# A change to a kernel

A Trainium2 kernel in raw Bass. Each change is traced through the code before it is run; then its result is given, and at the end why.

## The inputs

From the reference program:

~~~python
kernel_name = 'mk_seq_postln_d1_jaxref_r8_cdbf9e'
_drawn_inputs = setup_inputs
def setup_inputs(seed: int=0):
    np.random.seed(seed)
    _w = jnp.asarray
    def _L0_attn_setup():
        import jax, jax.numpy as jnp
        import numpy as np
        N_HEADS = 16
        HEAD_DIM = 64
        DIM = 128
        BATCH = 2
        SEQ = 256
        key = jax.random.key(seed)
        ks = jax.random.split(key, 6)
        hd = N_HEADS * HEAD_DIM
        scale_in = 1.0 / np.sqrt(DIM)
        scale_out = 1.0 / np.sqrt(hd)
        return {'x': jax.random.normal(ks[0], (BATCH, SEQ, DIM), dtype=jnp.float32), 'Wq': jax.random.normal(ks[1], (DIM, hd), dtype=jnp.float32) * scale_in, 'Wk': jax.random.normal(ks[2], (DIM, hd), dtype=jnp.float32) * scale_in, 'Wv': jax.random.normal(ks[3], (DIM, hd), dtype=jnp.float32) * scale_in, 'Wo': jax.random.normal(ks[4], (hd, DIM), dtype=jnp.float32) * scale_out, 'bo': jnp.zeros((DIM,), dtype=jnp.float32)}
    _L0_attn_in = _L0_attn_setup()
    def _L0_ffn_setup():
        import jax, jax.numpy as jnp
        import numpy as np
        TOP_K = 2
        key = jax.random.key(seed)
        k1, k2, k3, k4 = jax.random.split(key, 4)
        B, S, H, F, E = (2, 256, 128, 352, 8)
        hidden_states = jax.random.normal(k1, (B, S, H), dtype=jnp.float32)
        wqkv = jax.random.normal(k2, (3 * E, H), dtype=jnp.float32) * 0.02
        w1 = jax.random.normal(k3, (E, 2 * F, H), dtype=jnp.float32) * 0.02
        w2 = jax.random.normal(k4, (E, H, F), dtype=jnp.float32) * 0.02
        return {'hidden_states': hidden_states, 'wqkv': wqkv, 'w1': w1, 'w2': w2}
    _L0_ffn_in = _L0_ffn_setup()
    _d = {'L0_attn_x': _L0_attn_in['x'], 'L0_attn_Wq': _L0_attn_in['Wq'], 'L0_attn_Wk': _L0_attn_in['Wk'], 'L0_attn_Wv': _L0_attn_in['Wv'], 'L0_attn_Wo': _L0_attn_in['Wo'], 'L0_attn_bo': _L0_attn_in['bo'], 'L0_ffn_wqkv': _L0_ffn_in['wqkv'], 'L0_ffn_w1': _L0_ffn_in['w1'], 'L0_ffn_w2': _L0_ffn_in['w2']}
    _x0 = _d['L0_attn_x']
    _d['L0_attn_x'] = jax.random.normal(jax.random.fold_in(jax.random.key(seed), 1), (2, 1024, 128), dtype=_x0.dtype)
    del _x0
    return _d
def setup_inputs(seed=0):
    import zlib
    import numpy as np
    out = dict(_drawn_inputs(seed))
    spreads = {'L0_attn_bo': (0.0, 0.1)}
    factors = {'L0_ffn_wqkv': 8.0, 'L0_ffn_w1': 8.0, 'L0_ffn_w2': 8.0}
    for name, (base, spread) in spreads.items():
        noise = np.random.default_rng([zlib.crc32(name.encode()), seed]).standard_normal(out[name].shape)
        drawn = base * np.exp(spread * noise) if base else spread * noise
        out[name] = jnp.asarray(drawn.astype(out[name].dtype))
    for name, factor in factors.items():
        out[name] = (out[name] * factor).astype(out[name].dtype)
    return out
~~~

## The kernel

This version passes the check below. Parts that the changes do not touch are left out, as marked.

~~~python
from contextlib import ExitStack
import concourse.bass as bass
from concourse import mybir
ALU = mybir.AluOpType
ACT = mybir.ActivationFunctionType
AX = mybir.AxisListType
F32 = mybir.dt.float32
F32R = mybir.dt.float32r
F16 = mybir.dt.float16
I32 = mybir.dt.int32
P = 128
B, S, D = 2, 1024, 128
H, HD = 16, 64
E, F = 8, 352
T = B * S // P
TB = S // P
PAIRS = B * H // 2
VW = 2 * HD + 1
EPS = 1e-5
# ... lines 20 to 27 left out
CH = 8
PCH = 2 * CH
HALF = PAIRS // 2
LEAD_S = 3
LEAD_M = 14
PRO_MISC = 9
P1_TILE = 8
# ... lines 35 to 52 stand in the diff
ROW = D + 2
NOWHERE = 1 << 20
F_CHUNKS = [(0, 128), (128, 128), (256, 96)]
def jobs_of(pp):
    def has(kind, k):
        if kind == "project":
            return pp + 2 < PAIRS
        if kind == "maxima":
            return k == 1 or pp + 1 < PAIRS
        if kind == "values":
            return pp < HALF
        return pp > 0
    own = {slot: job for slot, job in JOBS.items() if has(*job)}
    own.update({slot: job for (pair, slot), job in FRONT_JOBS.items() if pair == pp})
    left = [(slot, *own[slot]) for slot in sorted(own)]
    return {slot: (kind, k, number) for number, (slot, kind, k) in enumerate(left)}
def first_job(pp):
    return PRO_MISC + sum(len(jobs_of(i)) for i in range(pp))
def projected(pp):
    return first_job(pp) + 1 + max(number for kind, _, number in jobs_of(pp).values() if kind == "project")
def value_tile(j):
    batch, j = divmod(j, 2 * TB)
    h, i = divmod(j, TB)
    return batch * TB + i, h
class Front:
    def __init__(self, nc, ctx, y, v):
        sb = lambda name, shape, dt: ctx.enter_context(nc.sbuf_tensor(name, shape, dt))
        sem = lambda name: ctx.enter_context(nc.semaphore(name))
# ... lines 81 to 86 left out
        self.prod = first_values[:, end:end + 2 * TB * E * E].bitcast(F32).rearrange("p (t e f) -> p t e f", e=E, f=E)
        end += 2 * TB * E * E
        self.pv = first_values[:, end:end + 2 * TB * E * E].bitcast(F32).rearrange("p (t e f) -> p t e f", e=E, f=E)
        self.stats = sb("stats", [P, T, 6], F32)
        self.mv = sb("mv", [P, T, 2], F32)
        self.rstd = sb("rstd", [P, T], F32)
        self.square = sb("square", [P, T], F32)
        self.shift = sb("shift", [P, T], F32)
        self.wg = sb("wg", [P, 3 * E], F32)
        self.mixed = sb("mixed", [P, TB, 3 * E], F32)
        self.g = sb("g", [P, 8, TB, E], F32)
        self.one = sb("one", [P, 5, TB], F32)
        self.rank = sb("rank", [P, E], F32)
        self.hot = sb("hot", [P, 2, TB, E], F32)
        self.chosen = sb("chosen", [P, PAD + TB, E], F32)
        self.cum = sb("cum", [P, 2, PAD + TB, E], F32)
        self.before = sb("before", [P, P], F32)
        self.ones = sb("ones", [P, P], F32)
        self.steps128 = sb("steps128", [P, TB], F32)
        self.block_no = sb("block_no", [P, NBB], F32)
        self.below = sb("below", [P, E, E], F32)
        self.ranked = sb("ranked", [P, TB * E + E], F32)
        self.over = sb("over", [P, E, TB], F32)
        self.tally = sb("tally", [P, 3, E], F32)
        self.summed = sb("summed", [P, E, E], F32)
        self.place = sb("place", [P, TB, E], F32)
        self.picked = sb("picked", [P, 2, TB, E], F32)
        self.where = sb("where", [P, 2, TB], F32)
        self.where_i = sb("where_i", [P, B, 2, TB], I32)
        self.passed = sb("passed", [1, NBB, E], F32)
# ... lines 117 to 130 stand in the diff
        nc.gpsimd.memset(f.ones[:], 1.0).then_inc(f.s_const, 1)
    if k == 1:
        pool.wait_ge(f.s_const, 1)
        nc.gpsimd.affine_select(out=f.before[:], in_=f.ones[:], compare_op=ALU.is_gt, fill=0.0, base=0,
                                pattern=[[1, P]], channel_multiplier=-1).then_inc(f.s_const, 1)
    if k == 2:
        nc.gpsimd.memset(f.below[:], 1.0).then_inc(f.s_const, 1)
    if k == 3:
        pool.wait_ge(f.s_const, 3)
        nc.gpsimd.affine_select(out=f.below[:], in_=f.below[:], compare_op=ALU.is_gt, fill=0.0, base=0,
                                pattern=[[1, E], [-1, E]], channel_multiplier=0).then_inc(f.s_const, 1)
    if k == 4:
        nc.gpsimd.iota(f.steps128[:], pattern=[[P, TB]], base=0, channel_multiplier=0,
                       allow_small_or_imprecise_dtypes=True).then_inc(f.s_const, 1)
    if k == 5:
        nc.gpsimd.iota(f.block_no[:], pattern=[[1, NBB]], base=0, channel_multiplier=0,
                       allow_small_or_imprecise_dtypes=True).then_inc(f.s_const, 1)
    if k == 6:
        nc.gpsimd.iota(f.rank[:], pattern=[[-1, E]], base=E, channel_multiplier=0,
                       allow_small_or_imprecise_dtypes=True).then_inc(f.s_const, 1)
    if k == 7:
        nc.gpsimd.memset(f.chosen[:, 0:PAD, :], 0.0).then_inc(f.s_const, 1)
    if k == 8:
        nc.gpsimd.memset(f.cum[:, :, 0:PAD, :], 0.0).then_inc(f.s_const, 1)
def row_ids(nc, f, b, done):
    for k in range(2):
        nc.gpsimd.iota(f.rows[b][:, k, :, D:D + 1].rearrange("p t c -> p (t c)").bitcast(I32), pattern=[[2 * P, TB]],
# ... lines 158 to 290 stand in the diff
    return mm
def front_rank(nc, f, out):
    nc.tensor.matmul(out[:, 0:TB * E], f.before[:], f.chosen[:, PAD:, :].rearrange("p t e -> p (t e)"),
                     start=True, stop=False)
    nc.tensor.matmul(out[:, 0:TB * E], f.ones[:], f.cum[:, 0, PAD - 1:PAD + TB - 1, :].rearrange("p t e -> p (t e)"),
# ... lines 296 to 302 stand in the diff
    f = mem["front"]
    with ExitStack() as ctx:
        sb = lambda name, shape, dt: ctx.enter_context(nc.sbuf_tensor(name, shape, dt))
        sem = lambda name: ctx.enter_context(nc.semaphore(name))
        bo = sb("bo", [P, D], F32)
# ... lines 308 to 332 left out
        sps = ctx.enter_context(nc.psum_tensor("sps", [P, 2, 1024], F32))
# ... lines 334 to 353 left out
        s_scores, s_maxmm, s_misc, s_pv = sem("s_scores"), sem("s_maxmm"), sem("s_misc"), sem("s_pv")
        s_exp, s_hi = sem("s_exp"), sem("s_hi")
        s_mx, s_used, s_oevac = sem("s_mx"), sem("s_used"), sem("s_oevac")
# ... lines 357 to 407 left out
        def _(pe):
            def scores(pp, a, c, n):
                par = pp % 2
                half, kk = divmod(c, CH // 2)
# ... lines 412 to 456 left out
            def turn_maxima(a, job, items):
                pe.wait_ge(s_mx, items)
                pe.wait_ge(s_used, job)
                nc.tensor.transpose(misc[0:TB, 0:P], mx[:, a, :], mem["ident"][:]).then_inc(s_misc, 1)
            def turn_output(par, half, job, units):
                pe.wait_ge(s_oevac, units)
                pe.wait_ge(s_used, job)
                for q in range(4):
                    mm = nc.tensor.transpose(misc[:, q * P:(q + 1) * P], mem["ao"][:, par, 4 * half + q, :],
# ... lines 466 to 472 stand in the diff
                mm.then_inc(s_misc, 1)
            def project_output(par, job, loads):
                pe.wait_ge(s_wo, loads)
                pe.wait_ge(s_used, job)
# ... lines 477 to 480 left out
            def values(pp, a, c, n):
                batch, it = divmod(pp, HALF)
                half, kk = divmod(c, CH // 2)
# ... lines 484 to 529 left out
            for pp in range(PAIRS):
                par = pp % 2
                jobs, job = jobs_of(pp), first_job(pp)
                for s in range(PCH):
# ... lines 534 to 540 left out
                    if s in jobs:
                        kind, k, number = jobs[s]
# ... lines 543 to 549 left out
                        if kind == "project":
                            pe.wait_ge(s_used, j)
                            project(pp + 2, k, misc[:]).then_inc(s_misc, 1)
                        if kind == "values":
                            pe.wait_ge(s_used, j)
                            values_of(value, misc[:]).then_inc(s_misc, 1)
                            value += 1
                        if kind == "turnx":
                            turn_tokens(k, j)
                        if kind == "mix":
                            pe.wait_ge(f.s_wg, 16)
                            pe.wait_ge(s_used, j)
# ... lines 562 to 568 stand in the diff
        def _(act):
            def exps(n):
# ... lines 571 to 574 left out
            def send_max(par, a, jobs, sent):
                act.wait_ge(s_used, jobs)
# ... lines 577 to 593 left out
            def early_high_values(j):
# ... lines 595 to 597 left out
                src = sps[:, j // 2 % 2, j % 2 * 512:(j % 2 + 1) * 512]
# ... lines 599 to 629 left out
            for pp in range(PAIRS):
                par = pp % 2
                jobs, job = jobs_of(pp), first_job(pp)
                for s in range(PCH):
                    kind, k, number = jobs.get(s - 1, (None, 0, 0))
# ... lines 635 to 638 left out
                    kind, k, number = jobs.get(s, (None, 0, 0))
# ... lines 640 to 650 left out
        def _(pool):
            def low_parts(n):
                pool.wait_ge(s_exp, n + 1)
                nc.gpsimd.tensor_tensor(pl[:, n % 4, :], p32[:, n % 4, :], ph[:, n % 4, :],
                                        ALU.subtract).then_inc(s_subp, 1)
# ... lines 656 to 667 left out
            def early_low_values(j):
                t, h = value_tile(j)
                rows = v[:, t, h * H // 2:(h + 1) * H // 2, :]
# ... lines 671 to 675 left out
            nc.gpsimd.tensor_scalar(w32[:], w_raw[2], scales[:, 3:4], None, ALU.mult).then_inc(s_wv32, 1)
            pool.wait_ge(s_whi, 3)
            pool.wait_ge(s_wv32, 1)
            nc.gpsimd.tensor_tensor(w_lo[:, 2, :], w32[:], w_hi[:, 2, :], ALU.subtract).then_inc(s_wvlo, 1)
            for j in range(PRO_V):
                early_low_values(j)
                if j < FRONT_CONSTANTS:
                    front_constant(nc, pool, f, j)
                if j == FRONT_CONSTANTS:
                    row_ids(nc, f, 0, mem["s_ids"])
            pool.wait_ge(s_x, 16)
# ... lines 687 to 694 stand in the diff
                pp, i = divmod(item, PCH)
                dve.wait_ge(s_maxmm, item + 1)
                nc.vector.tensor_reduce(mx[:, i // TB, i % TB:i % TB + 1], mps[:], AX.X, ALU.max).then_inc(s_mx, 1)
            def low_values(j):
                t, h = value_tile(j)
                rows = v[:, t, h * H // 2:(h + 1) * H // 2, :]
                dve.wait_ge(s_vhi, j + 1)
                nc.vector.scalar_tensor_tensor(
                    out=rows[:, :, HD + 1:VW], in0=misc[:].rearrange("p (h c) -> p h c", c=HD), scalar=V_UNIT,
                    in1=rows[:, :, 0:HD], op0=ALU.mult, op1=ALU.subtract)\
                    .then_inc(s_used, 1)
# ... lines 706 to 717 left out
            def add_output(pp, half, job):
                dve.wait_ge(s_misc, job + 1)
                tiles = slice(pp // HALF * TB + 4 * half, pp // HALF * TB + 4 * half + 4)
# ... lines 721 to 783 left out
            for pp in range(PAIRS):
                par = pp % 2
                jobs, job = jobs_of(pp), first_job(pp)
                for s in range(PCH):
# ... lines 788 to 791 left out
                    kind, k, number = jobs.get(s - 1, (None, 0, 0)) if s else late
# ... lines 793 to 801 left out
                    if kind == "add" and s not in jobs:
                        add_output(pp - 1, k, job + number)
                    if kind == "project":
                        rest_of_piece(k, 4 * pp + 9 + k)
                    if kind == "values" and not (s == 0 and s in jobs):
                        low_values(value)
# ... lines 808 to 815 stand in the diff
def mixture(nc, io, mem):
    f = mem["front"]
    YB = 16
    FINAL = NBB + 8
    PARTS = 8 + REFINED
    with ExitStack() as ctx:
        sb = lambda name, shape, dt: ctx.enter_context(nc.sbuf_tensor(name, shape, dt))
        sem = lambda name: ctx.enter_context(nc.semaphore(name))
# ... lines 824 to 838 left out
        back = sb("back", [P, T, 2, D], F32)
        bank = ctx.enter_context(nc.psum_tensor("bank", [P, 8, 512], F32))
# ... lines 841 to 845 left out
        heT_bank, y_bank, rank_bank = bank[:, 4, 0:3 * P], bank[:, 5, 0:D], bank[:, 3, 0:TB * E + E]
# ... lines 847 to 857 left out
        s_ready, s_final, s_out = sem("s_ready"), sem("s_final"), sem("s_out")
# ... lines 859 to 894 left out
        def _(pe):
            for half in range(2):
                for q in range(4):
                    tr = nc.tensor.transpose(bank[:, half, q * P:(q + 1) * P], mem["ao"][:, 1, 4 * half + q, :],
                                             mem["ident"][:])
                tr.then_inc(s_ao, 1)
            for half in range(2):
                pe.wait_ge(s_aoT, half + 1)
                for q in range(4):
                    mm = nc.tensor.matmul(bank[:, 3 + half, q * D:(q + 1) * D], aoT[:, half, q * P:(q + 1) * P],
# ... lines 905 to 911 stand in the diff
            pe.wait_ge(f.s_wg, 16)
            for half in range(2):
# ... lines 914 to 920 stand in the diff
                if i >= 2:
                    pe.wait_ge(s_xlo, i - 1)
                nc.tensor.transpose(x_of(i), xb[:, i % NBB, 0:D], mem["ident"][:]).then_inc(s_xt, 1)
# ... lines 924 to 941 left out
            def down(i, owner_of):
# ... lines 943 to 945 left out
                for c, (off, n) in enumerate(F_CHUNKS):
                    w = w2[0:n, bass.ds(owner_of, 1), c, :].rearrange("p e d -> p (e d)")
# ... lines 948 to 954 stand in the diff
            pe.wait_ge(s_w2, 16 * 2 * E)
            owners = {}
            for i in range(B * NBB + 2):
                if i < B * NBB:
                    owners[i] = pe.value_load(f.owner_i[0:1, i:i + 1], min_val=0, max_val=E - 1)
                    hidden(i, owners[i])
# ... lines 961 to 1017 left out
        def _(pool):
            def send_rows(b):
                for t in range(TB):
                    for slot in range(2):
                        nc.gpsimd.indirect_dma_start(
# ... lines 1023 to 1034 stand in the diff
                nc.gpsimd.indirect_dma_start(
                    io["home"][:, :], bass.IndirectOffsetOnAxis(xb[:, i % NBB, D:D + 1].bitcast(I32), 0),
                    yb[:, i % YB, :], None, bounds_check=2 * T * P - 1, oob_is_err=False).then_inc(s_gone[i % NBB], 16)
        @block.vector
        def _(dve):
# ... lines 1040 to 1051 stand in the diff
            part("statistics", 1)
# ... lines 1053 to 1061 stand in the diff
            low_weights(0)
            low_weights(1)
            dve.wait_ge(s_mixed, 1)
            part("multiply")
# ... lines 1066 to 1086 stand in the diff
                dve.wait_ge(s_xhi, i + 1)
                nc.vector.tensor_tensor(x_lo[:, i % 2, :], x_of(i), x_hi[:, i % 2, :], ALU.subtract).then_inc(s_xlo, 1)
            def gated(i):
# ... lines 1090 to 1092 left out
                nc.vector.tensor_tensor(he[:, i % 2, :], silu[:, i % 2, :], g_of(i), ALU.mult).then_inc(s_he, 1)
            def take_hidden(i):
                dve.wait_ge(s_het, i + 1)
                if i >= 2:
# ... lines 1097 to 1117 stand in the diff
                if i >= 1:
                    take_hidden(i - 1)
                if i < B * NBB:
                    gated(i)
                if i + 2 < B * NBB:
# ... lines 1123 to 1127 left out
def bass_transformer_layer_moe(nc, x, xT, Wq, Wk, Wv, Wo, bo, wqkvT, w1T, w2T, out):
    io = dict(x=x, xT=xT, Wq=Wq, Wk=Wk, Wv=Wv, Wo=Wo, bo=bo, wqkvT=wqkvT, w1T=w1T, w2T=w2T, out=out)
    io["sorted"] = nc.dram_tensor("sorted", [B * NBB * P, ROW], F32, kind="Internal").ap()
    io["home"] = nc.dram_tensor("home", [2 * T * P, D], F32, kind="Internal").ap()
    with ExitStack() as ctx:
        sb = lambda name, shape, dt: ctx.enter_context(nc.sbuf_tensor(name, shape, dt))
        mem = {
            "pad": sb("pad", [P, ROW], F32),
            "s_padded": ctx.enter_context(nc.semaphore("s_padded")),
# ... lines 1137 to 1142 left out
            "s_ids": ctx.enter_context(nc.semaphore("s_ids")),
# ... lines 1144 to 1148 left out
def kernel(L0_attn_x, L0_attn_Wq, L0_attn_Wk, L0_attn_Wv, L0_attn_Wo, L0_attn_bo, L0_ffn_wqkv, L0_ffn_w1, L0_ffn_w2):
# ... lines 1150 to 1153 left out
    ins = {
# ... lines 1155 to 1171 left out
~~~

## The check

Each version is built for the chip and then run in the instruction-level simulator with its race detector on. The run must end, and the outputs must be finite and agree with the reference within bounds. A version can fail by a data race, a semaphore race, a deadlock, NaN or inf, wrong values, a read of memory that it has not written, or a refusal by the build. The simulator fills memory that was never written with NaN and refuses most reads of bytes that still belong to an earlier tile.

## Change 1, to the kernel above

~~~diff
--- before.py
+++ after.py
@@ -35,18 +35,25 @@
 PRO_V = T
 JOBS = {0: ("values", 0), 1: ("maxima", 1), 2: ("project", 0), 4: ("project", 1), 6: ("project", 2), 8: ("project", 3),
         10: ("maxima", 0), 11: ("turn", 0), 12: ("add", 0), 13: ("turn", 1), 14: ("add", 1), 15: ("values", 1)}
-FRONT_JOBS = {(10, 15): ("turnx", 0), (11, 15): ("turnx", 1), (12, 15): ("mix", 0), (14, 6): ("rank", 0)}
-FRONT_VECTOR = {(9, 0): ("statistics", 0), (9, 1): ("statistics", 1), (9, 2): ("statistics", 2), (9, 6): ("spread", 0),
-                (9, 10): ("spread", 1), (9, 11): ("root", 0), (9, 14): ("root", 1),
-                (10, 0): ("root", 2), (10, 1): ("root", 3), (10, 2): ("apply", 0), (10, 6): ("apply", 1),
-                (10, 10): ("apply", 2), (10, 11): ("rows", 0), (10, 14): ("rows", 1), (11, 1): ("rows", 2),
-                (11, 6): ("rows", 3),
-                (13, 1): ("multiply", 0), (13, 2): ("top", 0), (13, 6): ("subtract", 0),
-                (13, 10): ("values", 0), (13, 11): ("sums", 0), (13, 14): ("sums", 1), (14, 0): ("logits", 0),
-                (14, 1): ("choose", 0), (14, 2): ("choose", 1), (14, 3): ("choose", 2), (14, 5): ("count", 0),
-                (14, 9): ("weights", 0), (14, 10): ("weights", 1), (14, 11): ("places", 0), (14, 14): ("places", 1),
-                (15, 0): ("places", 2), (15, 1): ("owners", 0), (15, 2): ("owners", 1)}
-FRONT_SCALAR = {(13, 8): "products", (14, 2): "logits"}
+FRONT_JOBS = {(10, 15): ("turnx", 0), (11, 15): ("turnx", 1), (12, 15): ("mix", 0), (14, 15): ("rank", 0)}
+FRONT_WORK = (("vector", 9, 0, "statistics", 0), ("vector", 9, 1, "statistics", 1), ("vector", 9, 2, "statistics", 2),
+              ("vector", 9, 6, "spread", 0), ("vector", 9, 10, "spread", 1),
+              ("pool", 9, 14, "widen", 0), ("vector", 9, 14, "halve", 0),
+              ("pool", 10, 1, "root", 0), ("pool", 10, 1, "root", 1), ("pool", 10, 2, "root", 2), ("pool", 10, 3, "root", 3),
+              ("pool", 10, 4, "apply", 0), ("pool", 10, 5, "apply", 1), ("pool", 10, 6, "apply", 2), ("pool", 10, 7, "apply", 3),
+              ("pool", 10, 8, "rows", 0), ("pool", 10, 10, "rows", 1), ("pool", 10, 12, "rows", 2), ("pool", 10, 14, "rows", 3),
+              ("pool", 13, 4, "multiply", 0), ("vector", 13, 6, "top", 0), ("pool", 13, 10, "subtract", 0),
+              ("vector", 13, 10, "sums", 0), ("vector", 13, 11, "invert", 0), ("pool", 13, 12, "values", 0),
+              ("vector", 13, 14, "sums", 1), ("pool", 14, 2, "ratio", 0), ("vector", 14, 1, "best", 0),
+              ("pool", 14, 5, "margin", 0), ("pool", 14, 5, "match", 0), ("vector", 14, 5, "first", 0),
+              ("pool", 14, 9, "match", 1), ("vector", 14, 8, "second", 0), ("pool", 14, 12, "match", 2),
+              ("vector", 14, 11, "first", 1), ("pool", 14, 15, "match", 3), ("pool", 14, 15, "count", 0),
+              ("pool", 15, 0, "share", 0), ("vector", 15, 1, "total", 0), ("pool", 15, 4, "share", 1),
+              ("vector", 15, 4, "weight", 0), ("pool", 15, 5, "over", 0), ("vector", 15, 5, "tally", 0),
+              ("pool", 15, 8, "summed", 0), ("vector", 15, 7, "tally", 1), ("pool", 15, 11, "place", 0),
+              ("vector", 15, 10, "where", 0), ("pool", 15, 14, "where", 1), ("pool", 15, 14, "passed", 0),
+              ("vector", 15, 13, "owner", 0), ("pool", 15, 15, "owner", 1))
+FRONT_SCALAR = {(13, 9): "products", (14, 4): "logits"}
 PIECES = ((0, 3), (3, 6), (6, 8))
 PAD = 4
 NBB = T + E - 1
@@ -117,14 +124,27 @@
         self.owner = sb("owner", [1, NBB], F32)
         self.owner_i = sb("owner_i", [1, B * NBB], I32)
         self.rows = [sb("rows0", [P, 2, TB, ROW], F32)]
-        self.s_chain, self.s_wg, self.s_w1, self.s_const = sem("s_chain"), sem("s_wg"), sem("s_w1"), sem("s_const")
-        self.s_normed, self.s_shift, self.s_gexp = sem("s_normed"), sem("s_shift"), sem("s_gexp")
-        self.s_cum, self.s_where, self.s_owner = sem("s_cum"), sem("s_where"), sem("s_owner")
-        self.steps = 0
-    def then(self, dve, ins):
-        self.steps += 1
-        ins.then_inc(self.s_chain, 1)
-        dve.wait_ge(self.s_chain, self.steps)
+        self.s_wg, self.s_w1, self.s_const, self.s_gexp = sem("s_wg"), sem("s_w1"), sem("s_const"), sem("s_gexp")
+        self.s_chain = {"vector": sem("s_vector_chain"), "pool": sem("s_pool_chain")}
+        self.s_part = [{"vector": sem("s_vector_part"), "pool": sem("s_pool_part")}, {"vector": sem("s_late_part")}]
+        self.steps = {"vector": 0, "pool": 0}
+    def then(self, engine, name, ins):
+        self.steps[name] += 1
+        ins.then_inc(self.s_chain[name], 1)
+        engine.wait_ge(self.s_chain[name], self.steps[name])
+    def number(self, kind, k):
+        return [work[3:] for work in FRONT_WORK].index((kind, k))
+    def parts_before(self, b, name, number):
+        return sum(b == 1 or work[0] == name for work in FRONT_WORK[:number])
+    def wait_before(self, engine, b, number):
+        for name, done in self.s_part[b].items():
+            before = self.parts_before(b, name, number)
+            if before:
+                engine.wait_ge(done, before)
+    def wait_part(self, engine, b, kind, k):
+        number = self.number(kind, k)
+        name = FRONT_WORK[number][0] if b == 0 else "vector"
+        engine.wait_ge(self.s_part[b][name], self.parts_before(b, name, number + 1))
 FRONT_CONSTANTS = 9
 def front_constant(nc, pool, f, k):
     if k == 0:
@@ -158,133 +178,152 @@
                        base=2 * S * b + k, channel_multiplier=2).then_inc(done, 1)
 HALF_ONE = 0x5F3759DF
 REFINED = 3
-def root_of(nc, dve, f, tiles, step):
+def root_of(nc, unit, then, f, tiles, step):
     variance, root, square = f.mv[:, tiles, 1], f.rstd[:, tiles], f.square[:, tiles]
     if step == 0:
-        f.then(dve, nc.vector.tensor_scalar(variance, variance, EPS, None, ALU.add))
-        f.then(dve, nc.vector.tensor_scalar(square.bitcast(I32), f.mv[:].bitcast(I32)[:, tiles, 1], 1, None,
-                                            ALU.logical_shift_right))
-        f.then(dve, nc.vector.tensor_scalar(root.bitcast(I32), square.bitcast(I32), -1.0, float(HALF_ONE), ALU.mult,
-                                            ALU.add))
-    if step > 0:
-        f.then(dve, nc.vector.tensor_tensor(square, root, root, ALU.mult))
-        f.then(dve, nc.vector.scalar_tensor_tensor(out=square, in0=square, scalar=-0.5, in1=variance, op0=ALU.mult,
-                                                   op1=ALU.mult))
-        f.then(dve, nc.vector.scalar_tensor_tensor(out=root, in0=square, scalar=1.5, in1=root, op0=ALU.add,
-                                                   op1=ALU.mult))
-def shift_of(nc, f, tiles):
-    return nc.vector.scalar_tensor_tensor(out=f.shift[:, tiles], in0=f.mv[:, tiles, 0], scalar=-1.0,
-                                          in1=f.rstd[:, tiles], op0=ALU.mult, op1=ALU.mult)
-def statistics_of(nc, dve, f, tiles):
+        return unit.tensor_scalar(root.bitcast(I32), square.bitcast(I32), -1.0, float(HALF_ONE), ALU.mult, ALU.add)
+    then(unit.tensor_tensor(square, root, root, ALU.mult))
+    then(unit.tensor_tensor(square, square, variance, ALU.mult))
+    then(unit.tensor_scalar(square, square, -0.5, 1.5, ALU.mult, ALU.add))
+    return unit.tensor_tensor(root, root, square, ALU.mult)
+def halve_of(nc, f, tiles):
+    return nc.vector.tensor_scalar(f.square[:, tiles].bitcast(I32), f.mv[:].bitcast(I32)[:, tiles, 1], 1, None,
+                                   ALU.logical_shift_right)
+def shift_of(nc, unit, then, f, tiles):
+    then(unit.tensor_tensor(f.shift[:, tiles], f.mv[:, tiles, 0], f.rstd[:, tiles], ALU.mult))
+    return unit.tensor_scalar(f.shift[:, tiles], f.shift[:, tiles], -1.0, None, ALU.mult)
+def statistics_of(nc, f, tiles):
     for t in tiles:
         ins = nc.vector.bn_stats(f.stats[:, t, :], f.y[:, t, :])
-    f.then(dve, ins)
-def spread_of(nc, dve, f, tiles):
+    return ins
+def spread_of(nc, f, tiles):
     for t in tiles:
         ins = nc.vector.bn_aggr(f.mv[:, t, :], f.stats[:, t, :])
-    f.then(dve, ins)
-def front_part(nc, dve, f, b, kind, k):
+    return ins
+def front_part(nc, engine, name, f, b, kind, k):
+    unit = nc.vector if name == "vector" else nc.gpsimd
+    then = lambda ins: f.then(engine, name, ins)
     tiles = slice(b * TB, (b + 1) * TB)
     full = [P, TB, E, E]
     across = lambda x: x.unsqueeze(3).broadcast_to(full)
     along = lambda x: x.unsqueeze(2).broadcast_to(full)
     each = lambda x: x.unsqueeze(2).broadcast_to([P, x.shape[1], E])
+    both = lambda x: x.unsqueeze(1).broadcast_to([P, 2, TB, E])
     ranks = f.rank[:].unsqueeze(1).broadcast_to([P, TB, E])
     g, one, hot, prod = f.g, f.one, f.hot, f.prod
-    def largest(logits, top, first, hot_of, scratch):
-        f.then(dve, nc.vector.tensor_tensor(scratch, logits, each(top), ALU.is_equal))
-        f.then(dve, nc.vector.tensor_tensor(scratch, scratch, ranks, ALU.mult))
-        f.then(dve, nc.vector.tensor_reduce(first, scratch, AX.X, ALU.max))
-        f.then(dve, nc.vector.tensor_tensor(hot_of, ranks, each(first), ALU.is_equal))
+    def compared(out, left, right, op):
+        if name == "vector":
+            return unit.tensor_tensor(out, left, right, op)
+        then(unit.tensor_tensor(out, left, right, ALU.subtract))
+        return unit.tensor_scalar(out, out, 0.0, None, op)
+    f.wait_before(engine, b, f.number(kind, k))
     if kind == "statistics":
-        statistics_of(nc, dve, f, range(b * TB + PIECES[k][0], b * TB + PIECES[k][1]))
+        last = statistics_of(nc, f, range(b * TB + PIECES[k][0], b * TB + PIECES[k][1]))
     if kind == "spread":
-        spread_of(nc, dve, f, range(b * TB + 4 * k, b * TB + 4 * k + 4))
+        last = spread_of(nc, f, range(b * TB + 4 * k, b * TB + 4 * k + 4))
+    if kind == "widen":
+        last = unit.tensor_scalar(f.mv[:, tiles, 1], f.mv[:, tiles, 1], EPS, None, ALU.add)
+    if kind == "halve":
+        last = halve_of(nc, f, tiles)
     if kind == "root":
-        root_of(nc, dve, f, tiles, k)
+        last = root_of(nc, unit, then, f, tiles, k)
         if k == REFINED:
-            f.then(dve, shift_of(nc, f, tiles))
+            then(last)
+            last = shift_of(nc, unit, then, f, tiles)
     if kind == "apply":
-        for t in range(b * TB + PIECES[k][0], b * TB + PIECES[k][1]):
-            ins = nc.vector.tensor_scalar(f.y[:, t, :], f.y[:, t, :], f.rstd[:, t:t + 1], f.shift[:, t:t + 1],
-                                          ALU.mult, ALU.add)
-        ins.then_inc(f.s_normed, 1)
+        for t in range(b * TB + 2 * k, b * TB + 2 * k + 2):
+            last = unit.tensor_scalar(f.y[:, t, :], f.y[:, t, :], f.rstd[:, t:t + 1], f.shift[:, t:t + 1],
+                                      ALU.mult, ALU.add)
     if kind == "rows":
         slot, half = divmod(k, 2)
-        if k == 0:
-            dve.wait_ge(f.s_normed, 3 * b + 3)
-        nc.vector.tensor_copy(f.rows[b][:, slot, 4 * half:4 * half + 4, 0:D],
-                              f.y[:, b * TB + 4 * half:b * TB + 4 * half + 4, :])
+        last = unit.tensor_copy(f.rows[b][:, slot, 4 * half:4 * half + 4, 0:D],
+                                f.y[:, b * TB + 4 * half:b * TB + 4 * half + 4, :])
     if kind == "multiply":
-        f.then(dve, nc.vector.tensor_tensor(prod, across(f.mixed[:, :, 0:E]), along(f.mixed[:, :, E:2 * E]), ALU.mult))
+        last = unit.tensor_tensor(prod, across(f.mixed[:, :, 0:E]), along(f.mixed[:, :, E:2 * E]), ALU.mult)
     if kind == "top":
-        f.then(dve, nc.vector.tensor_reduce(g[:, 0], prod, AX.X, ALU.max))
+        last = unit.tensor_reduce(g[:, 0], prod, AX.X, ALU.max)
     if kind == "subtract":
-        nc.vector.tensor_tensor(prod, prod, across(g[:, 0]), ALU.subtract).then_inc(f.s_shift, 1)
+        last = unit.tensor_tensor(prod, prod, across(g[:, 0]), ALU.subtract)
     if kind == "values":
-        dve.wait_ge(f.s_gexp, 2 * b + 1)
-        f.then(dve, nc.vector.tensor_tensor(f.pv, prod, along(f.mixed[:, :, 2 * E:3 * E]), ALU.mult))
+        engine.wait_ge(f.s_gexp, 2 * b + 1)
+        last = unit.tensor_tensor(f.pv, prod, along(f.mixed[:, :, 2 * E:3 * E]), ALU.mult)
     if kind == "sums":
-        f.then(dve, nc.vector.tensor_reduce(g[:, 1 + k], f.pv if k else prod, AX.X, ALU.add))
-    if kind == "logits":
-        f.then(dve, nc.vector.reciprocal(g[:, 3], g[:, 1]))
-        f.then(dve, nc.vector.tensor_tensor(g[:, 3], g[:, 2], g[:, 3], ALU.mult))
-        f.then(dve, nc.vector.tensor_reduce(one[:, 0], g[:, 3], AX.X, ALU.max))
-        nc.vector.tensor_tensor(g[:, 4], g[:, 3], each(one[:, 0]), ALU.subtract).then_inc(f.s_shift, 1)
-    if kind == "choose" and k == 0:
-        dve.wait_ge(f.s_const, FRONT_CONSTANTS)
-        largest(g[:, 3], one[:, 0, :], one[:, 1, :], hot[:, 0], g[:, 6])
-    if kind == "choose" and k == 1:
-        f.then(dve, nc.vector.scalar_tensor_tensor(out=g[:, 7], in0=hot[:, 0], scalar=-3e38, in1=g[:, 3],
-                                                   op0=ALU.mult, op1=ALU.add))
-        f.then(dve, nc.vector.tensor_reduce(one[:, 2, :], g[:, 7], AX.X, ALU.max))
-    if kind == "choose" and k == 2:
-        largest(g[:, 7], one[:, 2, :], one[:, 3, :], hot[:, 1], g[:, 6])
+        engine.wait_ge(f.s_gexp, 2 * b + 1)
+        last = unit.tensor_reduce(g[:, 1 + k], f.pv if k else prod, AX.X, ALU.add)
+    if kind == "invert":
+        last = unit.reciprocal(g[:, 3], g[:, 1])
+    if kind == "ratio":
+        last = unit.tensor_tensor(g[:, 3], g[:, 2], g[:, 3], ALU.mult)
+    if kind == "best":
+        last = unit.tensor_reduce(one[:, 0], g[:, 3], AX.X, ALU.max)
+    if kind == "margin":
+        last = unit.tensor_tensor(g[:, 4], g[:, 3], each(one[:, 0]), ALU.subtract)
+    if kind == "match":
+        engine.wait_ge(f.s_const, FRONT_CONSTANTS)
+        logits, top, first = (g[:, 3], one[:, 0], one[:, 1]) if k < 2 else (g[:, 7], one[:, 2], one[:, 3])
+        if k in (0, 2):
+            then(compared(g[:, 6], logits, each(top), ALU.is_equal))
+            last = unit.tensor_tensor(g[:, 6], g[:, 6], ranks, ALU.mult)
+        else:
+            last = compared(hot[:, k // 2], ranks, each(first), ALU.is_equal)
+        if k == 1:
+            then(last)
+            then(unit.tensor_scalar(g[:, 7], hot[:, 0], -3e38, None, ALU.mult))
+            last = unit.tensor_tensor(g[:, 7], g[:, 7], g[:, 3], ALU.add)
+    if kind == "first":
+        last = unit.tensor_reduce(one[:, 1 + 2 * k], g[:, 6], AX.X, ALU.max)
+    if kind == "second":
+        last = unit.tensor_reduce(one[:, 2], g[:, 7], AX.X, ALU.max)
     if kind == "count":
-        f.then(dve, nc.vector.tensor_tensor(f.chosen[:, PAD:, :], hot[:, 0], hot[:, 1], ALU.add))
+        then(unit.tensor_tensor(f.chosen[:, PAD:, :], hot[:, 0], hot[:, 1], ALU.add))
         src = f.chosen[:]
         for n, d in enumerate((1, 2, 4)):
             dst = f.cum[:, n % 2]
-            ins = nc.vector.tensor_tensor(dst[:, PAD:, :], src[:, PAD:, :], src[:, PAD - d:PAD + TB - d, :], ALU.add)
+            last = unit.tensor_tensor(dst[:, PAD:, :], src[:, PAD:, :], src[:, PAD - d:PAD + TB - d, :], ALU.add)
             if n < 2:
-                f.then(dve, ins)
+                then(last)
             src = dst
-        ins.then_inc(f.s_cum, 1)
-    if kind == "weights" and k == 0:
-        dve.wait_ge(f.s_gexp, 2 * b + 2)
-        f.then(dve, nc.vector.tensor_tensor(g[:, 6], g[:, 4], f.chosen[:, PAD:, :], ALU.mult))
-        f.then(dve, nc.vector.tensor_reduce(one[:, 4, :], g[:, 6], AX.X, ALU.add))
-        f.then(dve, nc.vector.reciprocal(one[:, 3, :], one[:, 4, :]))
-        f.then(dve, nc.vector.tensor_tensor(g[:, 7], g[:, 6], each(one[:, 3, :]), ALU.mult))
-    if kind == "weights" and k == 1:
-        f.then(dve, nc.vector.tensor_tensor(f.picked[:], hot[:], g[:, 7].unsqueeze(1).broadcast_to([P, 2, TB, E]),
-                                            ALU.mult))
-        f.then(dve, nc.vector.tensor_reduce(f.rows[b][:, :, :, D + 1], f.picked[:], AX.X, ALU.add))
-    if kind == "places" and k == 0:
+    if kind == "share" and k == 0:
+        engine.wait_ge(f.s_gexp, 2 * b + 2)
+        last = unit.tensor_tensor(g[:, 6], g[:, 4], f.chosen[:, PAD:, :], ALU.mult)
+    if kind == "total":
+        then(unit.tensor_reduce(one[:, 4], g[:, 6], AX.X, ALU.add))
+        last = unit.reciprocal(one[:, 3], one[:, 4])
+    if kind == "share" and k == 1:
+        then(unit.tensor_tensor(g[:, 7], g[:, 6], each(one[:, 3]), ALU.mult))
+        last = unit.tensor_tensor(f.picked[:], hot[:], both(g[:, 7]), ALU.mult)
+    if kind == "weight":
+        last = unit.tensor_reduce(f.rows[b][:, :, :, D + 1], f.picked[:], AX.X, ALU.add)
+    if kind == "over":
         totals = f.ranked[:, TB * E:TB * E + E]
-        f.then(dve, nc.vector.tensor_tensor(f.over[:], totals.unsqueeze(2).broadcast_to([P, E, TB]),
-                                            f.steps128[:].unsqueeze(1).broadcast_to([P, E, TB]), ALU.is_gt))
-        f.then(dve, nc.vector.tensor_reduce(f.tally[:, 0], f.over[:], AX.X, ALU.add))
-        f.then(dve, nc.vector.tensor_tensor(f.summed[:], f.below[:], f.tally[:, 0].unsqueeze(1).broadcast_to([P, E, E]),
-                                            ALU.mult))
-        f.then(dve, nc.vector.tensor_reduce(f.tally[:, 1], f.summed[:], AX.X, ALU.add))
-    if kind == "places" and k == 1:
-        f.then(dve, nc.vector.scalar_tensor_tensor(
-            out=f.place[:], in0=f.tally[:, 1].unsqueeze(1).broadcast_to([P, TB, E]), scalar=float(P),
-            in1=f.ranked[:, 0:TB * E].rearrange("p (t e) -> p t e", e=E), op0=ALU.mult, op1=ALU.add))
-        f.then(dve, nc.vector.tensor_tensor(f.picked[:], hot[:], f.place[:].unsqueeze(1).broadcast_to([P, 2, TB, E]),
-                                            ALU.mult))
-    if kind == "places" and k == 2:
-        f.then(dve, nc.vector.tensor_reduce(f.where[:], f.picked[:], AX.X, ALU.add))
-        nc.vector.tensor_scalar(f.where_i[:, b], f.where[:], float(b * NBB * P), None, ALU.add).then_inc(f.s_where, 1)
-    if kind == "owners" and k == 0:
-        f.then(dve, nc.vector.tensor_tensor(f.tally[:, 2], f.tally[:, 0], f.tally[:, 1], ALU.add))
-        f.then(dve, nc.vector.tensor_tensor(f.passed[:], f.block_no[0:1, :].unsqueeze(2).broadcast_to([1, NBB, E]),
-                                            f.tally[0:1, 2].unsqueeze(1).broadcast_to([1, NBB, E]), ALU.is_ge))
-    if kind == "owners" and k == 1:
-        f.then(dve, nc.vector.tensor_reduce(f.owner[:], f.passed[:], AX.X, ALU.add))
-        nc.vector.tensor_scalar(f.owner_i[:, b * NBB:(b + 1) * NBB], f.owner[:], float(E - 1), None,
-                                ALU.min).then_inc(f.s_owner, 1)
+        last = compared(f.over[:], totals.unsqueeze(2).broadcast_to([P, E, TB]),
+                        f.steps128[:].unsqueeze(1).broadcast_to([P, E, TB]), ALU.is_gt)
+    if kind == "tally":
+        last = unit.tensor_reduce(f.tally[:, k], f.summed[:] if k else f.over[:], AX.X, ALU.add)
+    if kind == "summed":
+        last = unit.tensor_tensor(f.summed[:], f.below[:], f.tally[:, 0].unsqueeze(1).broadcast_to([P, E, E]), ALU.mult)
+    if kind == "place":
+        then(unit.tensor_scalar(f.tally[:, 2], f.tally[:, 1], float(P), None, ALU.mult))
+        then(unit.tensor_tensor(f.place[:], f.tally[:, 2].unsqueeze(1).broadcast_to([P, TB, E]),
+                                f.ranked[:, 0:TB * E].rearrange("p (t e) -> p t e", e=E), ALU.add))
+        last = unit.tensor_tensor(f.picked[:], hot[:], both(f.place[:]), ALU.mult)
+    if kind == "where" and k == 0:
+        last = unit.tensor_reduce(f.where[:], f.picked[:], AX.X, ALU.add)
+    if kind == "where" and k == 1:
+        last = unit.tensor_scalar(f.where_i[:, b], f.where[:], float(b * NBB * P), None, ALU.add)
+    if kind == "passed":
+        then(unit.tensor_tensor(f.tally[:, 2], f.tally[:, 0], f.tally[:, 1], ALU.add))
+        last = compared(f.passed[:], f.block_no[0:1, :].unsqueeze(2).broadcast_to([1, NBB, E]),
+                        f.tally[0:1, 2].unsqueeze(1).broadcast_to([1, NBB, E]), ALU.is_ge)
+    if kind == "owner" and k == 0:
+        last = unit.tensor_reduce(f.owner[:], f.passed[:], AX.X, ALU.add)
+    if kind == "owner" and k == 1:
+        last = unit.tensor_scalar(f.owner_i[:, b * NBB:(b + 1) * NBB], f.owner[:], float(E - 1), None, ALU.min)
+    last.then_inc(f.s_part[b][name], 1)
+def front_at(nc, engine, name, f, pp, s):
+    for on, pair, step, kind, k in FRONT_WORK:
+        if (on, pair, step) == (name, pp, s):
+            front_part(nc, engine, name, f, 0, kind, k)
 def front_mix(nc, f, out, tiles):
     for i in tiles:
         mm = nc.tensor.matmul(out[:, i * 3 * E:(i + 1) * 3 * E], f.x1T[:, i * P:(i + 1) * P], f.wg[:], start=True, stop=True)
@@ -296,7 +335,7 @@
                      start=False, stop=True)
     return nc.tensor.matmul(out[:, TB * E:TB * E + E], f.ones[:], f.cum[:, 0, PAD + TB - 1, :], start=True, stop=True)
 def front_exp(nc, act, f, b, kind):
-    act.wait_ge(f.s_shift, 2 * b + (1 if kind == "products" else 2))
+    f.wait_part(act, b, "subtract" if kind == "products" else "margin", 0)
     part = f.prod if kind == "products" else f.g[:, 4]
     nc.scalar.activation(part, part, ACT.Exp).then_inc(f.s_gexp, 1)
 def attention(nc, io, mem):
@@ -466,7 +505,7 @@
                                              mem["ident"][:])
                 mm.then_inc(s_misc, 1)
             def turn_tokens(half, job):
-                pe.wait_ge(f.s_normed, 2 + half)
+                f.wait_part(pe, 0, "apply", 2 * half + 1)
                 pe.wait_ge(s_used, job)
                 for q in range(4):
                     mm = nc.tensor.transpose(misc[:, q * P:(q + 1) * P], mem["y"][:, 4 * half + q, :], mem["ident"][:])
@@ -562,7 +601,7 @@
                             front_mix(nc, f, misc, range(TB)).then_inc(s_misc, 1)
                         if kind == "rank":
                             pe.wait_ge(f.s_const, FRONT_CONSTANTS)
-                            pe.wait_ge(f.s_cum, 1)
+                            f.wait_part(pe, 0, "count", 0)
                             pe.wait_ge(s_used, j)
                             front_rank(nc, f, misc).then_inc(s_misc, 1)
         @block.scalar
@@ -687,8 +726,10 @@
             pool.wait_ge(s_bo, 16)
             nc.gpsimd.tensor_tensor(mem["y"][:], mem["y"][:], bo[:].unsqueeze(1).broadcast_to([P, T, D]),
                                     ALU.add).then_inc(s_xbo, 1)
-            for n in range(PAIRS * PCH):
-                low_parts(n)
+            for pp in range(PAIRS):
+                for s in range(PCH):
+                    low_parts(PCH * pp + s)
+                    front_at(nc, pool, "pool", f, pp, s)
         @block.vector
         def _(dve):
             def reduce_max(item):
@@ -808,8 +849,7 @@
                         value += 1
                     if kind in ("turnx", "mix", "rank"):
                         take_front(kind, k, job + number)
-                    if (pp, s) in FRONT_VECTOR:
-                        front_part(nc, dve, f, 0, *FRONT_VECTOR[pp, s])
+                    front_at(nc, dve, "vector", f, pp, s)
                 late = jobs.get(PCH - 1, (None, 0, 0))
                 late = (late[0], late[1], late[2] - len(jobs))
                 normalise(par, 1, 1, 4 * pp + 3)
@@ -905,7 +945,7 @@
                                           mem["wo"][:, 1, :], start=True, stop=True)
                 mm.then_inc(s_wout, 1)
             for half in range(2):
-                pe.wait_ge(f.s_normed, 3 + 2 + half)
+                f.wait_part(pe, 1, "apply", 2 * half + 1)
                 for q in range(4):
                     tr = nc.tensor.transpose(tps[:, half, q * P:(q + 1) * P], y[:, TB + 4 * half + q, :], mem["ident"][:])
                 tr.then_inc(s_turn, 1)
@@ -914,7 +954,7 @@
                 pe.wait_ge(s_taken, half + 1)
                 mm = front_mix(nc, f, mps, range(4 * half, 4 * half + 4))
             mm.then_inc(s_mixmm, 1)
-            pe.wait_ge(f.s_cum, 2)
+            f.wait_part(pe, 1, "count", 0)
             front_rank(nc, f, rank_bank).then_inc(s_rank, 1)
             def turn_block(i):
                 pe.wait_ge(s_xb[i % NBB], 16 * (i // NBB) + 16)
@@ -948,7 +988,8 @@
                     mm = nc.tensor.matmul(y_bank, heT[0:n, i % 2, c * P:(c + 1) * P], w, start=(c == 0),
                                           stop=(c == len(F_CHUNKS) - 1))
                 mm.then_inc(s_ymm, 1)
-            pe.wait_ge(f.s_owner, 2)
+            f.wait_part(pe, 0, "owner", 1)
+            f.wait_part(pe, 1, "owner", 1)
             turn_block(0)
             turn_block(1)
             pe.wait_ge(s_wlo, E)
@@ -1023,12 +1064,13 @@
                             io["sorted"][:, :], bass.IndirectOffsetOnAxis(f.where_i[:, b, slot, t:t + 1], 0),
                             f.rows[b][:, slot, t, :], None).then_inc(s_sent[b], 16)
             pool.wait_ge(mem["s_padded"], 16)
-            pool.wait_ge(f.s_where, 1)
+            f.wait_part(pool, 0, "weight", 0)
+            f.wait_part(pool, 0, "where", 1)
             pool.wait_ge(mem["s_ids"], 2)
             send_rows(0)
             row_ids(nc, f, 1, s_ids)
             pool.wait_ge(s_ids, 2)
-            pool.wait_ge(f.s_where, 2)
+            f.wait_part(pool, 1, "where", 1)
             send_rows(1)
             for i in range(B * NBB):
                 pool.wait_ge(s_yb, i + 1)
@@ -1040,12 +1082,12 @@
             def add_output(half):
                 tiles = slice(TB + 4 * half, TB + 4 * half + 4)
                 dve.wait_ge(s_wout, half + 1)
-                f.then(dve, nc.vector.tensor_tensor(y[:, tiles, :], bank[:, 3 + half, :].rearrange(
+                f.then(dve, "vector", nc.vector.tensor_tensor(y[:, tiles, :], bank[:, 3 + half, :].rearrange(
                     "p (q d) -> p q d", q=4), y[:, tiles, :], ALU.add))
             def low_weights(e):
                 dve.wait_ge(s_whi, e + 1)
                 nc.vector.tensor_tensor(w1_lo[:, e, :], w1[:, e, :], w1_hi[:, e, :], ALU.subtract).then_inc(s_wlo, 1)
-            part = lambda kind, k=0: front_part(nc, dve, f, 1, kind, k)
+            part = lambda kind, k=0: front_part(nc, dve, "vector", f, 1, kind, k)
             add_output(0)
             part("statistics", 0)
             add_output(1)
@@ -1053,9 +1095,11 @@
             part("statistics", 2)
             part("spread", 0)
             part("spread", 1)
+            part("widen")
+            part("halve")
             for k in range(REFINED + 1):
                 part("root", k)
-            for k in range(len(PIECES)):
+            for k in range(4):
                 part("apply", k)
             for k in range(4):
                 part("rows", k)
@@ -1066,21 +1110,37 @@
             part("top")
             part("subtract")
             low_weights(2)
+            part("sums", 0)
+            part("invert")
             part("values")
-            part("sums", 0)
             part("sums", 1)
-            part("logits")
-            for k in range(3):
-                part("choose", k)
+            part("ratio")
+            part("best")
+            part("margin")
+            part("match", 0)
+            part("first", 0)
+            part("match", 1)
+            part("second")
+            part("match", 2)
+            part("first", 1)
+            part("match", 3)
             part("count")
-            part("weights", 0)
-            part("weights", 1)
+            part("share", 0)
+            part("total")
+            part("share", 1)
+            part("weight")
             dve.wait_ge(s_rank, 1)
-            f.then(dve, nc.vector.tensor_copy(f.ranked[:], rank_bank))
-            for k in range(3):
-                part("places", k)
-            part("owners", 0)
-            part("owners", 1)
+            f.then(dve, "vector", nc.vector.tensor_copy(f.ranked[:], rank_bank))
+            part("over")
+            part("tally", 0)
+            part("summed")
+            part("tally", 1)
+            part("place")
+            part("where", 0)
+            part("where", 1)
+            part("passed")
+            part("owner", 0)
+            part("owner", 1)
             for e in range(3, E):
                 low_weights(e)
             def split_block(i):
@@ -1097,21 +1157,26 @@
                     dve.wait_ge(s_ymm, i - 1)
                 nc.vector.tensor_copy(heT[:, i % 2, 0:2 * P], heT_bank[:, 0:2 * P])
                 nc.vector.tensor_copy(heT[0:F - 2 * P, i % 2, 2 * P:], heT_bank[0:F - 2 * P, 2 * P:]).then_inc(s_heT, 1)
+            then = lambda ins: f.then(dve, "vector", ins)
             def final_part(b, step):
                 if step < 4:
                     k, slot = 2 * b + step // 2, step % 2
                     group = slice(4 * k, 4 * k + 4)
                     dve.wait_ge(s_back[k], 16)
-                    f.then(dve, nc.vector.tensor_tensor(y[:, group, :], y[:, group, :], back[:, group, slot, :], ALU.add))
+                    f.then(dve, "vector", nc.vector.tensor_tensor(y[:, group, :], y[:, group, :], back[:, group, slot, :], ALU.add))
                 if step in (4, 5):
                     k = 2 * b + step - 4
-                    statistics_of(nc, dve, f, range(4 * k, 4 * k + 4))
+                    then(statistics_of(nc, f, range(4 * k, 4 * k + 4)))
                 if step == 6:
-                    spread_of(nc, dve, f, range(b * TB, (b + 1) * TB))
+                    then(spread_of(nc, f, range(b * TB, (b + 1) * TB)))
                 if step >= 7:
-                    root_of(nc, dve, f, slice(b * TB, (b + 1) * TB), step - 7)
+                    if step == 7:
+                        then(nc.vector.tensor_scalar(f.mv[:, b * TB:(b + 1) * TB, 1], f.mv[:, b * TB:(b + 1) * TB, 1],
+                                                     EPS, None, ALU.add))
+                        then(halve_of(nc, f, slice(b * TB, (b + 1) * TB)))
+                    then(root_of(nc, nc.vector, then, f, slice(b * TB, (b + 1) * TB), step - 7))
                 if step == PARTS - 1:
-                    shift_of(nc, f, slice(b * TB, (b + 1) * TB)).then_inc(s_ready, 1)
+                    shift_of(nc, nc.vector, then, f, slice(b * TB, (b + 1) * TB)).then_inc(s_ready, 1)
             split_block(0)
             split_block(1)
             for i in range(B * NBB + 1):
~~~

### Trace

1. Hunks in order.
   - Schedule: `rank` job moves from (14,6) to (14,15). `FRONT_VECTOR` becomes `FRONT_WORK`, split between vector and pool. `FRONT_SCALAR` becomes (13,9) and (14,4).
   - `Front`: six semaphores (`s_chain`, `s_normed`, `s_shift`, `s_cum`, `s_where`, `s_owner`) are replaced by two chains and three part counters. Adds `wait_before` and `wait_part`.
   - `root_of`, `shift_of`, `front_part`: smaller operations, touching `mv`, `rstd`, `square`, `shift`, `y`, `rows`, `prod`, `pv`, `g`, `one`, `hot`, `cum`, `tally`, `picked`, `where_i`, `owner_i`.
   - `front_exp`, `turn_tokens`, `rank`: waits on part counters.
   - Pool loop: `low_parts` then `front_at`. Vector loop: `front_at`.
   - `mixture`: waits, part order for b=1, `final_part`.

2. Counters need each engine to run its parts in list order. Vector keys run 9:0,1,2,6,10,14; 13:6,10,11,14; 14:1,5,8,11; 15:1,4,5,7,10,13. Pool keys run 9:14; 10:1,1,2,3,4,5,6,7,8,10,12,14; 13:4,10,12; 14:2,5,5,9,12,15,15; 15:0,4,5,8,11,14,14,15. Both ascend, and ties keep list order in `front_at`. Every `(kind, k)` pair is unique, so `index` finds the right entry. `last.then_inc(f.s_part[b][name], 1)` gives one increment per part, from one engine per semaphore.

3. For b=1, `parts_before` returns the list index on "vector" because `b == 1 or ...` is true for every entry. The calls in `mixture` read statistics 0-2, spread 0-1, widen, halve, root 0-3, apply 0-3, rows 0-3, multiply, top, subtract, sums 0, invert, values, sums 1, ratio, best, margin, match 0, first 0, match 1, second, match 2, first 1, match 3, count, share 0, total, share 1, weight, over, tally 0, summed, tally 1, place, where 0-1, passed, owner 0-1. This is the list order, so no wait asks for a later part.

4. Does every b=0 part see its inputs? `wait_before` waits on both counters for all earlier entries, the engine's own included. Example: `root 0` waits for vector 6 (halve) and pool 1 (widen). `halve` waits for pool 1, so it reads variance with EPS added. Inside parts, dependent steps go through `then`. This matters on Pool, where the Trainium skill (GPSIMD reference) says consecutive instructions do not synchronise the cores; the chain and the part waits cover it.

5. `apply` steps two tiles: k=1 ends tile 3, k=3 ends tile 7. `turn_tokens` waits for `apply, 2*half+1`, tiles 4·half to 4·half+3. That matches.

6. Inputs not produced by a part: `f.mixed`. `multiply` on pool at (13,4) waits for vector 6 and pool 13 only. The writer is `take_front("mix")`, consumed by vector at (13,0) from the job at (12,15), and no part follows it before (13,6). Is this a race? Pool first runs `low_parts(212)`, which waits `s_exp >= 213`. The maxima job at (13,1) on PE waits `pe.wait_ge(s_used, job)`, which requires the mix job to be consumed. ACT's `send_max` has `act.wait_ge(s_used, jobs)`, in a slot near 1 or 2, ahead of the exponentials for item 212 unless ACT runs far ahead. The bodies are left out, but this carries vector to ACT to pool through semaphores. Likely ordered, with some residual risk.

7. `f.ranked`: written by `take_front("rank")` at vector (15,0). `over` on pool (15,5) waits for vector parts through `weight` at (15,4), issued after that copy. The vector queue is strict FIFO, and `weight` itself follows `total`, which waited for pool. Closed by `wait_before`.

8. Job renumbering: at pair 14, slot 15 holds no own job, as `values` needs pp < 8. `jobs_of` renumbers, and `late` already carried slot-15 jobs for `turnx` and `mix`. PE at (14,15) waits for `count`, pool (14,15), which needs `first 1` from vector (14,11). Vector blocks for rank only at (15,0). No cycle.

9. Vector waits for pool one slot ahead: `best` (14,1) needs `ratio` (14,2); `second` 8 needs 9; `first 1` 11 needs 12; `tally 1` 7 needs 8; `where 0` 10 needs 11; `owner 0` 13 needs 14. Pool (14,2) needs `s_exp >= 227`. Scores for item 226 are issued `LEAD_S = 3` slots ahead, at PE (13,15). The vector has by then served all jobs through slot 0. Nothing in that path needs vector (14,2), so the waits resolve if ACT can reach exps(226).

10. ACT itself: at (13,9) `front_exp` waits for `subtract`, pool (13,10), after `low_parts(218)` with `s_exp >= 219`. At (14,4) it waits for `margin`, pool (14,5), needing `s_exp >= 230`. If ACT issued exps(n) only in slot n this would hang. The call lines are left out. Evidence for a lead: `sps` has two halves, so scores n+3 in PE slot n need exp(n+1) done, and ACT also consults `jobs.get(s)` in slot s, which PE produces in that slot. With ACT waiting there for PE's job of slot n before issuing exp(n+1), the passing kernel could itself hang if PE's scores precede the job. A lead of at least one slot is therefore indicated, not proven. Both changed keys sit exactly one slot behind the pool's.

11. Operands: pool receives `tensor_tensor` with subtract, mult and add, `tensor_scalar`, and `tensor_copy`, all on SBUF. Comparisons on pool go through `compared`: subtract, then `tensor_scalar` against 0.0. No pool part reads PSUM: `ranked` and `mixed` are SBUF tensors. Reductions and reciprocal stay on vector. The shift with `logical_shift_right` stays on vector in `halve`.

12. Values: `logits - top == 0` is the same test as equality for finite floats. `-3e38 * hot + g3` stays finite, and subtracting the second maximum stays near -3e38. The root step computes root·(1.5 − 0.5·root²·variance), as before. `place` is 128·tally1 + ranked. It overwrites `tally[2]`, which `passed` recomputes as tally0 + tally1 before use. Same values.

13. `final_part`: step 7 adds EPS, halves, then root 0; steps 8 to 10 refine; step 10 is `PARTS - 1` and runs `shift_of` after a chained root. `shift_of` increments `s_ready` after its second instruction. Correct.

14. `mixture` waits: `where 1` and `weight` precede `send_rows(0)`; for b=1, `where 1` is later than `weight` on the same counter. PE waits for `owner 1` on both counters before `value_load`. `picked`, `hot` and `g` are reused for b=1 without a wait on pool's batch-0 parts. PE likewise starts on the reused banks with no wait at the head of its function, which points to synchronisation between blocks; that boundary is not printed.

15. Weighing: ordering, counters and arithmetic close. The riskiest new access is pool's read of `f.mixed` in `multiply`, covered by the `s_used` wait and then `pool.wait_ge(s_exp, n + 1)`. The riskiest wait is ACT at (13,9) on pool (13,10), which rests on ACT leading by a slot. A deadlock there is the main alternative; the forecast is a pass.

Verdict before the run: it passes the check (chance of passing: 72 in 100).

### Result

The version failed with a data race.

~~~text
RaceCondition: Single-core race (core 0)
READ(mixed) without proper synchronization with prior op WRITE(mixed) which is DVE instruction #488, but this READ is only synchronized with DVE instructions through #487.
Prior Instruction I-12791 : DVE TensorCopy wait:S[s_misc]>=154 out=[dt.float32@mixed_set:[[192, 128], [1, 192]]] in=[dt.float32@misc_set:[[512, 128], [1, 192]]]  update:S[s_used]++1
Current Instruction I-11619 :  PL TensorTensor wait:S[s_pool_part]>=13 out=[dt.float32@v_set+6656:[[16512, 128], [1, 512]]] in=[dt.float32@mixed_set:[[192, 128], [24, 8], [1, 8], [0, 8]], dt.float32@mixed_set+8:[[192, 128], [24, 8], [0, 8], [1, 8]]] op=AluOpType.mult  update:S[s_pool_part]++1
~~~

## Trying a fix

The message names a Pool read of `mixed` and DVE's earlier copy into it, instruction #488; Pool is ordered only through #487. The copy waits for `s_misc` at 154 and increments `s_used`. It takes the mix job at (12,15), the last of pair 12. The new entry `("pool", 13, 4, "multiply", 0)` moved the reader off DVE. Its `s_pool_part` wait of 13 orders Pool's own parts, and the six earlier vector parts end at (9,14). Step 6 named this gap but trusted a path through ACT. A repair must make Pool wait for that copy: `first_job(13)` is 9 + 8 + 84 + 20 + 33 = 154, the `s_used` count after it. `ranked` needs no such wait, since `over` follows `weight`.

~~~diff
--- before.py
+++ after.py
@@ -730,4 +730,6 @@
                 for s in range(PCH):
                     low_parts(PCH * pp + s)
+                    if ("pool", pp, s, "multiply", 0) in FRONT_WORK:
+                        pool.wait_ge(s_used, first_job(pp))
                     front_at(nc, pool, "pool", f, pp, s)
         @block.vector
~~~

Each `misc` job waits for the previous jobs' `s_used` count, so 154 includes the mix copy, and Pool's later `values` read follows in order. The copy belongs to DVE's slot (13,0), before DVE waits for `multiply` at (13,6), so the wait should add no cycle. Left over are faults the race could hide: ACT waiting at (13,9) for Pool's (13,10), the later rank job, and aliases of `v`. A pass is more likely than not. Chance of passing: 74 in 100.

The patched version passed the check.

The pass confirms that Pool's wait for the mix copy's `s_used` count closes the race, and that `ranked` needed no wait of its own with `over` behind `weight`; the patched version was not run on a chip. It cures the fault and keeps the change whole, adding only an order that the data needs. `wait_before` still knows listed parts alone, so moving `over` ahead of every vector part after the rank copy would open the same gap for `ranked`. That every job raises `s_used` exactly once rests in part on left-out lines; the copy's printed wait for `s_misc` at 154, its printed increment of `s_used` and the pass agree with it.

## Why change 1 failed

Engines run independently, and only a semaphore orders one against another: the Trainium skill's architecture overview states the rule, and the message shows it applied. In the kernel before the change, `multiply` ran at (13,1) on the vector queue, after the mix copy at (13,0), so no wait across engines was needed. On a chip, Pool without the wait could read a stale `mixed`.

The trace in hindsight. Step 6 reached the exact access and then let it go: "Likely ordered, with some residual risk". It assumed that exponential 212 follows PE's maxima job or `send_max`. Yet `LEAD_S = 3`, as step 9 uses it, puts the scores of item 212 in PE slot (13,1), the same slot as that job. The order of scores and job inside the slot is not printed, so the job's `s_used` wait could not be taken to cover them. A slot "near 1 or 2" for `send_max` was a guess.

Step 15 then hardened this to "covered by the `s_used` wait", which is false: that wait stands on PE or ACT, and the message orders Pool's read only through #487, so the path through `s_exp` did not carry the copy to Pool. The claim in step 15 that ordering closes falls with it.

Step 7 had the right pattern for `ranked`, and the patched version passed without a further wait there. In step 10 "one slot behind" means the lower slot number: ACT's keys (13,9) and (14,4) come one slot before the pool's (13,10) and (14,5). The deadlock feared there did not appear.

To carry over. When work moves to another engine and waits are generated from a list of parts, check each input whose writer is not in that list, and require a semaphore path from that write to the reader, through the write's own increment or through that of a later instruction ordered after it, as `weight` does for `ranked`.
